# A change to a kernel

A Trainium2 kernel in Tile for eight cores. Each change is traced through the code before it is run; then its result is given, and at the end why.

## The inputs

From the reference program:

~~~python
kernel_name = 'mk_prb_d1_jaxref_r4_306c30'
_drawn_inputs = setup_float32
def setup_float32(seed: int=0):
    np.random.seed(seed)
    _w = jnp.asarray
    def _L0_attn_setup():
        import jax, jax.numpy as jnp
        import numpy as np
        import math
        NH, NKV, D = (32, 8, 128)
        def _alibi_slopes(n):
            cp2 = 2 ** math.floor(math.log2(n))
            base = 2.0 ** (-8.0 / cp2)
            slopes = base ** np.arange(1, cp2 + 1, dtype=np.float32)
            if cp2 != n:
                extra_base = 2.0 ** (-4.0 / cp2)
                extra = extra_base ** np.arange(1, 1 + 2 * (n - cp2), 2, dtype=np.float32)
                slopes = np.concatenate([slopes, extra])
            return slopes.astype(np.float32)
        key = jax.random.key(0)
        k1, k2, k3 = jax.random.split(key, 3)
        B, S, H = (4, 256, 1024)
        qkv_out = NH * D + 2 * NKV * D
        return {'hidden_states': jax.random.normal(k1, (B, S, H), jnp.float32) * 0.02, 'w_qkv': jax.random.normal(k2, (H, qkv_out), jnp.float32) * 0.02, 'w_o': jax.random.normal(k3, (NH * D, H), jnp.float32) * 0.02}
    _L0_attn_in = _L0_attn_setup()
    def _L0_ffn_setup():
        import jax, jax.numpy as jnp
        import numpy as np
        RANKS = (8, 16, 32, 64)
        TOPK = 1
        SCALING = 1.0 / 4
        key = jax.random.key(0)
        ks = jax.random.split(key, 7)
        D_IN, D_OUT, MAX_R, N_RANKS = (1024, 1024, 64, len(RANKS))
        B_, S_ = (4, 512)
        return {'hidden_states': jax.random.normal(ks[0], (B_, S_, D_IN), jnp.float32), 'W': jax.random.normal(ks[1], (D_OUT, D_IN), jnp.float32) * 0.02, 'b': jax.random.normal(ks[2], (D_OUT,), jnp.float32) * 0.02, 'A': jax.random.normal(ks[3], (MAX_R, D_IN), jnp.float32) * 0.02, 'B': jnp.zeros((D_OUT, MAX_R), jnp.float32) + jax.random.normal(ks[4], (D_OUT, MAX_R), jnp.float32) * 0.02, 'gate_w': jax.random.normal(ks[5], (N_RANKS, D_IN), jnp.float32) * 0.02, 'gate_b': jax.random.normal(ks[6], (N_RANKS,), jnp.float32) * 0.02}
    _L0_ffn_in = _L0_ffn_setup()
    _d = {'L0_attn_hidden_states': _L0_attn_in['hidden_states'], 'L0_attn_w_qkv': _L0_attn_in['w_qkv'], 'L0_attn_w_o': _L0_attn_in['w_o'], 'L0_ffn_W': _L0_ffn_in['W'], 'L0_ffn_b': _L0_ffn_in['b'], 'L0_ffn_A': _L0_ffn_in['A'], 'L0_ffn_B': _L0_ffn_in['B'], 'L0_ffn_gate_w': _L0_ffn_in['gate_w'], 'L0_ffn_gate_b': _L0_ffn_in['gate_b']}
    _x0 = _d['L0_attn_hidden_states']
    _d['L0_attn_hidden_states'] = jax.random.normal(jax.random.fold_in(jax.random.key(0), 1), (4, 512, 1024), dtype=_x0.dtype)
    del _x0
    return _d
def setup_float32(seed=0):
    import zlib
    import numpy as np
    out = dict(_drawn_inputs(seed))
    spreads = {}
    factors = {'L0_ffn_b': 3.562, 'L0_ffn_gate_b': 25.518}
    for name, (base, spread) in spreads.items():
        noise = np.random.default_rng([zlib.crc32(name.encode()), seed]).standard_normal(out[name].shape)
        drawn = base * np.exp(spread * noise) if base else spread * noise
        out[name] = jnp.asarray(drawn.astype(out[name].dtype))
    for name, factor in factors.items():
        out[name] = (out[name] * factor).astype(out[name].dtype)
    return out
def setup_inputs():
    return {k: jnp.asarray(v).astype(jnp.bfloat16) for k, v in setup_float32(0).items()}
~~~

## The kernel

This version passes the check below.

~~~python
from contextlib import ExitStack
import ml_dtypes
import numpy as np
import concourse.bass as bass
import concourse.tile as tile
from concourse import mybir
from concourse.libnrt import (
    PhysicalAddress,
    get_dma_mask_from_physical,
    logical_to_physical_core_id,
)
F32 = mybir.dt.float32
I32 = mybir.dt.int32
BF16 = mybir.dt.bfloat16
ALU = mybir.AluOpType
ACTF = mybir.ActivationFunctionType
POOL = mybir.EngineType.Pool
NB, S, H = 4, 512, 1024
NH, D = 16, 128
NG = 4
KC = 8
TB = 4
OH = 512
MASKED = 1.0e30
RL_LO, RL_HI = 1.0e-25, 1.0e25
def input_shard_spec():
    return {
        "L0_attn_hidden_states": (("core_a", "core_b"), None, None),
        "L0_attn_w_o": ("hbm", None),
        "L0_ffn_W": ("hbm", None),
        "L0_ffn_b": ("hbm",),
        "L0_ffn_B": ("hbm", None),
    }
def _dist_table():
    p = np.arange(128)[:, None]
    u = np.arange(512)[None, :]
    rel = 384 + p - u
    return np.where(rel >= 0, np.sqrt(np.maximum(rel, 0)), MASKED).astype(np.float32)
def _decay_table():
    p = np.arange(128)[:, None, None]
    u = np.arange(512)[None, None, :]
    rel = u - p
    base = 2.0 ** (-8.0 / 32)
    s = (base ** np.arange(1, 33, dtype=np.float32)).astype(np.float32)
    t = np.zeros((2, 128, NH, 512), np.float32)
    for r in range(2):
        sl = s[r * NH : (r + 1) * NH][None, :, None]
        t[r] = np.where(rel >= 0, np.exp(-sl * np.sqrt(np.maximum(rel, 0))), 0.0)
    return t.astype(ml_dtypes.bfloat16)
def _slopes():
    base = 2.0 ** (-8.0 / 32)
    s = (base ** np.arange(1, 33, dtype=np.float32)).astype(np.float32)
    t = np.zeros((8, 128, NH), np.float32)
    for r in range(8):
        t[r] = s[(r % 2) * NH : (r % 2) * NH + NH][None, :]
    return t
def _peer(arm, rank):
    first = arm.logical - arm.logical % 8
    phys = logical_to_physical_core_id(first + rank, arm.node_id_4, trn_type="TRN2")
    pa = PhysicalAddress.from_phys(phys, node_id=arm.node_id_4)
    mask = get_dma_mask_from_physical(int(arm) % 128, phys)
    return dict(pid=pa.pnc, routing_id=pa.rid, dma_engine_mask=mask)
def kernel(tc, ins, outs):
    nc = tc.nc
    x_in = ins["L0_attn_hidden_states"]
    wqkv = ins["L0_attn_w_qkv"]
    wo_in = ins["L0_attn_w_o"]
    w_in = ins["L0_ffn_W"]
    b_in = ins["L0_ffn_b"]
    a_in = ins["L0_ffn_A"]
    bb_in = ins["L0_ffn_B"]
    gw_in = ins["L0_ffn_gate_w"]
    gb_in = ins["L0_ffn_gate_b"]
    out = outs[0]
    dist_d = nc.inline_tensor(_dist_table(), name="dist_tab")
    slope_d = nc.inline_tensor(_slopes(), name="slope_tab")
    decay_d = nc.inline_tensor(_decay_table(), name="decay_tab")
    pid = nc.sync.partition_id()
    hh = pid % 2
    pid_act = nc.scalar.partition_id()
    with (
        tc.tile_pool(name="const", bufs=1) as cp,
        tc.tile_pool(name="work", bufs=2) as wp,
        tc.tile_pool(name="ps", bufs=2, space=bass.MemoryType.PSUM) as pp,
        ExitStack() as att,
    ):
        ap = att.enter_context(tc.tile_pool(name="att", bufs=2))
        warm = cp.tile([128, 512], BF16, name="warm")
        nc.vector.memset(warm[:], 0.0)
        wps = pp.tile([128, 512], F32, name="mm")
        for _ in range(12):
            nc.tensor.matmul(wps[:], lhsT=warm[:, :128], rhs=warm[:], start=True, stop=True)
        ident = cp.tile([128, 128], BF16, name="ident")
        nc.gpsimd.memset(ident[:], 0.0)
        nc.gpsimd.affine_select(
            out=ident[:], in_=ident[:], compare_op=ALU.not_equal, fill=1.0, base=0,
            pattern=[[-1, 128]], channel_multiplier=1,
        )
        mhalf = cp.tile([128, 1], F32, name="mhalf")
        nc.gpsimd.memset(mhalf[:], -0.5)
        eps_t = cp.tile([128, 1], F32, name="eps_t")
        nc.vector.memset(eps_t[:], 1.0e-5)
        root = cp.tile([128, 1], F32, name="root")
        nc.scalar.activation(out=root[:], in_=eps_t[:], func=ACTF.Sqrt)
        vt = cp.tile([128, TB, NG, D + 1], BF16, name="vt")
        nc.gpsimd.memset(vt[:, :, :, D : D + 1], 1.0)
        slots = cp.tile([128, TB, 8, OH], BF16, name="slots")
        recv = cp.tile([128, TB, OH], BF16, name="recv")
        xt = []
        for tb in range(TB):
            t = cp.tile([128, H], BF16, name=f"x{tb}", tag="nat", bufs=4)
            xt.append(t)
        def load_x(tb, eng):
            cols = ((0, 512), (512, H)) if tb == 0 else ((0, H),)
            for lo, hi in cols:
                load = eng.dma_start(
                    out=xt[tb][:, lo:hi], in_=x_in[0, tb * 128 : (tb + 1) * 128, lo:hi]
                )
                if eng is nc.sync:
                    tc.keep_in_program_order(load)
        load_x(0, nc.scalar)
        load_x(1, nc.scalar)
        def load_cols(name, src, off, n, parts=1, between=(), **kw):
            pool = kw.pop("pool", cp)
            t = pool.tile([128, KC, n], BF16, name=name, **kw)
            step = KC // parts
            for k in range(0, KC, step):
                load = nc.sync.dma_start(
                    out=t[:, k : k + step, :],
                    in_=src[128 * k : 128 * (k + step), bass.ds(off, n)].rearrange(
                        "(k p) c -> p k c", p=128
                    ),
                )
                if parts > 1:
                    tc.keep_in_program_order(load)
                for tb in between if k == 0 else ():
                    load_x(tb, nc.sync)
            return t
        def load_wq(g):
            return load_cols(
                f"wq{g}", wqkv, hh * 2048 + g * 512, 512, tag="wq", bufs=2, pool=ap
            )
        def load_decay(g):
            t = ap.tile([128, 4, 512], BF16, name=f"dec{g}", tag="dec", bufs=2)
            nc.sync.dma_start(
                out=t[:],
                in_=decay_d[bass.ds(hh, 1), :, 4 * g : 4 * g + 4, :].rearrange(
                    "o p h c -> (o p) h c"
                ),
            )
            return t
        wv = load_cols("wv", wqkv, hh * 512 + 5120, 512, parts=2, between=[2])
        load_x(3, nc.sync)
        wk = load_cols("wk", wqkv, hh * 512 + 4096, 512)
        wq = [load_wq(0)]
        dec = [load_decay(0)]
        gw = cp.tile([4, H], BF16, name="gw")
        nc.sync.dma_start(out=gw[:], in_=gw_in[:, :])
        bt = cp.tile([65, OH], BF16, name="bt")
        nc.sync.dma_start(out=bt[64:65, :], in_=b_in.rearrange("(o c) -> o c", o=1))
        gb16 = cp.tile([128, 4], BF16, name="gb16")
        nc.sync.dma_start(
            out=gb16[:], in_=gb_in.rearrange("(o c) -> o c", o=1).to_broadcast((128, 4))
        )
        xres = cp.tile([128, TB, OH], BF16, name="xres")
        nc.sync.dma_start(
            out=xres[:],
            in_=x_in[0, :, bass.ds(hh * OH, OH)].rearrange("(t p) c -> p t c", p=128),
        )
        wq.append(load_wq(1))
        dec.append(load_decay(1))
        wo_oth = cp.tile([128, NH, OH], BF16, name="wo_oth")
        wo_own = cp.tile([128, NH, OH], BF16, name="wo_own")
        wo_v = wo_in.rearrange("(h p) c -> p h c", p=128)
        nc.sync.dma_start(out=wo_oth[:], in_=wo_v[:, :, bass.ds((1 - hh) * OH, OH)])
        wq.append(load_wq(2))
        dec.append(load_decay(2))
        nc.sync.dma_start(out=wo_own[:], in_=wo_v[:, :, bass.ds(hh * OH, OH)])
        wq.append(load_wq(3))
        dec.append(load_decay(3))
        with tc.collective(
            replica_groups=[list(range(8))],
            shared_outs=[slots[:], recv[:]],
            sems=TB + 8,
        ) as cc:
            xnT = cp.tile([128, KC, S], BF16, name="xnT")
            keep = tc.keep_in_program_order
            rst, shift = {}, {}
            bns = {}
            def stats_half(tb, i):
                if tb not in bns:
                    bns[tb] = wp.tile([128, 2, 6], F32, name="bn")
                keep(nc.vector.bn_stats(
                    out=bns[tb][:, i, :], in_=xt[tb][:, i * 512 : (i + 1) * 512]
                ))
            def stats(tb):
                var = wp.tile([128, 1], F32, name="var")
                rs = rst[tb] = wp.tile([128, 1], F32, name="rs")
                if tb in bns:
                    st = wp.tile([128, 2], F32, name="mv")
                    keep(nc.vector.bn_aggr(out=st[:], in_=bns[tb][:]))
                    keep(nc.vector.tensor_scalar(
                        var[:], st[:, 1:2], 1.0e-5, None, op0=ALU.add
                    ))
                    shift[tb] = (st[:, 0:1], ALU.subtract)
                else:
                    junk = wp.tile([128, H], BF16, name="junk", bufs=1)
                    sm = wp.tile([128, 2], F32, name="sm")
                    keep(nc.scalar.activation(
                        out=junk[:], in_=xt[tb][:], func=ACTF.Copy, scale=-1.0 / H,
                        accum_out=sm[:, 0:1],
                    ))
                    keep(nc.scalar.activation(
                        out=junk[:], in_=xt[tb][:], func=ACTF.Square, bias=sm[:, 0:1],
                        accum_out=sm[:, 1:2],
                    ))
                    shift[tb] = (sm[:, 0:1], ALU.add)
                    keep(nc.scalar.activation(
                        out=rs[:], in_=sm[:, 1:2], func=ACTF.Sqrt, bias=eps_t[:],
                        scale=1.0 / H,
                    ))
                    return
                keep(nc.gpsimd.tensor_tensor(rs[:], var[:], mhalf[:], op=ALU.pow))
            def norm(tb, lo=0, hi=H):
                m, op = shift[tb]
                if tb not in bns:
                    keep(nc.vector.reciprocal(out=rst[tb][:], in_=rst[tb][:]))
                keep(nc.vector.tensor_scalar(
                    xt[tb][:, lo:hi], xt[tb][:, lo:hi], m, rst[tb][:], op0=op, op1=ALU.mult
                ))
            tps = {}
            def xpose(tb):
                if tb:
                    tp = pp.tile([128, KC, 128], BF16, name="pt")
                    tps[tb] = [tp[:, 0:4, :], tp[:, 4:8, :]]
                else:
                    tps[tb] = [pp.tile([128, 4, 128], BF16, name="pt")[:] for _ in range(2)]
                for k in range(KC):
                    keep(nc.tensor.transpose(
                        tps[tb][k // 4][:, k % 4, :], xt[tb][:, k * 128 : (k + 1) * 128],
                        ident[:],
                    ))
            def xcopy(tb):
                c = slice(tb * 128, (tb + 1) * 128)
                keep(nc.vector.tensor_copy(xnT[:, 0:4, c], tps[tb][0]))
                keep(nc.scalar.copy(xnT[:, 4:8, c], tps[tb][1]))
            vps = {}
            def proj_v(tb, ks=range(KC)):
                if tb not in vps:
                    vps[tb] = pp.tile([128, 512], F32, name="mm")
                for k in ks:
                    keep(nc.tensor.matmul(
                        vps[tb][:], lhsT=xnT[:, k, tb * 128 : (tb + 1) * 128],
                        rhs=wv[:, k, :], start=(k == 0), stop=(k == KC - 1),
                    ))
                if KC - 1 in ks:
                    keep(nc.scalar.copy(
                        vt[:, tb, :, 0:D], vps[tb][:].rearrange("p (g d) -> p g d", g=NG)
                    ))
            kt = cp.tile([128, NG, S], BF16, name="kt")
            def proj_k(g, ps, lo, hi):
                order = keep if g == 0 else (lambda ins: ins)
                for k in range(KC):
                    order(nc.tensor.matmul(
                        ps[:, lo:hi], lhsT=wk[:, k, g * 128 : (g + 1) * 128],
                        rhs=xnT[:, k, lo:hi], start=(k == 0), stop=(k == KC - 1),
                    ))
                if hi == S:
                    nc.vector.tensor_copy(kt[:, g, :], ps[:])
            stats_half(0, 0)
            stats_half(0, 1)
            stats(0)
            stats(1)
            norm(0, 0, 512)
            norm(0, 512, H)
            xpose(0)
            xcopy(0)
            norm(1)
            proj_v(0, range(4))
            xpose(1)
            stats_half(2, 0)
            xcopy(1)
            proj_v(0, range(4, KC))
            stats_half(2, 1)
            stats(2)
            stats(3)
            norm(2)
            proj_v(1, range(6))
            xpose(2)
            xcopy(2)
            proj_v(1, range(6, KC))
            proj_v(2, range(4))
            k0 = pp.tile([128, 512], F32, name="s")
            proj_k(0, k0, 0, 256)
            norm(3)
            xpose(3)
            xcopy(3)
            proj_v(2, range(4, KC))
            proj_v(3)
            proj_k(0, k0, 256, S)
            ablk = cp.tile([128, KC, 64], BF16, name="ablk")
            bblk = cp.tile([64, 16, 32], BF16, name="bblk")
            wblk = []
            for c in range(4):
                p = slice(32 * c, 32 * c + 32)
                for a in range(2):
                    nc.sync.dma_start(
                        out=ablk[p, :, 32 * a : 32 * a + 32],
                        in_=a_in[32 * a : 32 * a + 32, :].rearrange(
                            "j (k c i) -> j k c i", c=4, i=32
                        )[:, :, c, :],
                    )
            for c in range(2):
                p = slice(32 * c, 32 * c + 32)
                nc.sync.dma_start(
                    out=bblk[p, :, :],
                    in_=bb_in[:, p].rearrange("(a j) i -> j a i", j=32),
                )
            for k in range(KC):
                if k % 2 == 0:
                    wblk.append(
                        cp.tile([128, 2, 16, 32], BF16, name=f"w{k}", tag="nat", bufs=4)
                    )
                for c in range(4):
                    lo = 128 * k + 32 * c
                    nc.sync.dma_start(
                        out=wblk[-1][32 * c : 32 * c + 32, k % 2, :, :],
                        in_=w_in[:, lo : lo + 32].rearrange("(a j) i -> j a i", j=32),
                    )
            qts = {}
            ot = cp.tile([128, NH, S], BF16, name="ot")
            def proj_q(h):
                g, i = divmod(h, 4)
                ps = pp.tile([128, 512], F32, name="mm")
                for k in range(KC):
                    nc.tensor.matmul(
                        ps[:], lhsT=wq[g][:, k, i * 128 : (i + 1) * 128],
                        rhs=xnT[:, k, :], start=(k == 0), stop=(k == KC - 1),
                    )
                qts[h] = cp.tile([128, S], BF16, name="qt", tag="qt", bufs=4)
                nc.scalar.mul(qts[h][:], ps[:], float(D) ** -0.5)
            rlall = cp.tile([128, NH, TB], F32, name="rlall")
            SEG = {0: (0, 512), 1: (512, 384), 3: (896, 128), 2: (1024, 256)}
            def attn(h):
                g, i = divmod(h, 4)
                es = ap.tile([128, 1280], BF16, name="es")
                for js in ((0,), (1, 3), (2,)):
                    sp = pp.tile([128, 512], F32, name="s")
                    o = 0
                    for j in js:
                        n = 512 - 128 * j
                        nc.tensor.matmul(
                            sp[:, o : o + n], lhsT=kt[:, g, j * 128 : (j + 1) * 128],
                            rhs=qts[h][:, j * 128 :], start=True, stop=True,
                        )
                        o += n
                    lo = SEG[js[0]][0]
                    nc.scalar.activation(
                        out=es[:, lo : lo + o], in_=sp[:, :o], func=ACTF.Exp
                    )
                p = ap.tile([128, 1280], BF16, name="p")
                for j in range(TB):
                    lo, n = SEG[j]
                    nc.vector.tensor_tensor(
                        p[:, lo : lo + n], es[:, lo : lo + n], dec[g][:, i, 0:n],
                        op=ALU.mult,
                    )
                ob = ap.tile([128, TB, D], BF16, name="ob")
                for half in range(2):
                    op = pp.tile([128, 2, D + 1], F32, name="o")
                    for q2 in range(2):
                        qb = 2 * half + q2
                        for j in range(qb + 1):
                            c = SEG[j][0] + (qb - j) * 128
                            nc.tensor.matmul(
                                op[:, q2, :], lhsT=p[:, c : c + 128],
                                rhs=vt[:, j, g, :], start=(j == 0), stop=(j == qb),
                            )
                    rl = rlall[:, h, 2 * half : 2 * half + 2]
                    nc.vector.reciprocal(out=rl, in_=op[:, :, D])
                    nc.vector.tensor_tensor(
                        ob[:, 2 * half : 2 * half + 2, :], op[:, :, 0:D],
                        rl.unsqueeze(2).to_broadcast((128, 2, D)), op=ALU.mult,
                    )
                tp = pp.tile([128, TB, 128], BF16, name="pt")
                for qb in range(TB):
                    nc.tensor.transpose(tp[:, qb, :], ob[:, qb, :], ident[:])
                nc.scalar.copy(ot[:, h, :], tp[:].rearrange("p t c -> p (t c)"))
            def attn_safe(fp):
                dist = fp.tile([128, 512], F32, name="dist")
                nc.sync.dma_start(out=dist[:], in_=dist_d[:, :])
                slope = fp.tile([128, NH], F32, name="slope")
                nc.sync.dma_start(
                    out=slope[:],
                    in_=slope_d[bass.ds(pid, 1), :, :].rearrange("o p h -> (o p) h"),
                )
                for g in range(NG):
                    wqg = load_cols(
                        f"swq{g}", wqkv, hh * 2048 + g * 512, 512, tag="swq", pool=fp
                    )
                    for h in range(4 * g, 4 * g + 4):
                        head_safe(fp, h, wqg, dist, slope)
            def head_safe(fp, h, wqg, dist, slope):
                g, i = divmod(h, 4)
                ps = pp.tile([128, 512], F32, name="mm")
                for k in range(KC):
                    nc.tensor.matmul(
                        ps[:], lhsT=wqg[:, k, i * 128 : (i + 1) * 128],
                        rhs=xnT[:, k, :], start=(k == 0), stop=(k == KC - 1),
                    )
                qn = fp.tile([128, S], BF16, name="qn")
                nc.scalar.mul(qn[:], ps[:], -(float(D) ** -0.5))
                bias = fp.tile([128, 512], F32, name="bias")
                nc.gpsimd.tensor_scalar(
                    bias[:], dist[:], slope[:, h : h + 1], None, op0=ALU.mult
                )
                mn = fp.tile([128, 4], F32, name="mn")
                ls = fp.tile([128, 4], F32, name="ls")
                pq = []
                for qb in range(TB):
                    n = 128 * (qb + 1)
                    sp = pp.tile([128, 512], F32, name="s")
                    nc.tensor.matmul(
                        sp[:, :n], lhsT=qn[:, qb * 128 : (qb + 1) * 128],
                        rhs=kt[:, g, :n], start=True, stop=True,
                    )
                    sb = fp.tile([128, 512], F32, name="sb")
                    nc.vector.tensor_tensor_reduce(
                        out=sb[:, :n], in0=sp[:, :n], in1=bias[:, 512 - n :],
                        scale=1.0, scalar=3.0e38, op0=ALU.add, op1=ALU.min,
                        accum_out=mn[:, qb : qb + 1],
                    )
                    p = fp.tile([128, n], BF16, name=f"p{qb}")
                    nc.scalar.activation(
                        out=p[:, :n], in_=sb[:, :n], func=ACTF.Exp,
                        bias=mn[:, qb : qb + 1], scale=-1.0,
                        accum_out=ls[:, qb : qb + 1],
                    )
                    pq.append(p)
                rl = fp.tile([128, 4], F32, name="rl")
                nc.vector.reciprocal(out=rl[:], in_=ls[:])
                ptt = fp.tile([128, TB, S], BF16, name="ptt")
                for qb in range(TB):
                    n = 128 * (qb + 1)
                    dg = fp.tile([128, 128], BF16, name="dg")
                    nc.gpsimd.tensor_scalar(
                        dg[:], ident[:], rl[:, qb : qb + 1], None, op0=ALU.mult
                    )
                    tp = pp.tile([128, 4, 128], F32, name="pt")
                    for j in range(qb + 1):
                        nc.tensor.matmul(
                            tp[:, j, :], lhsT=pq[qb][:, j * 128 : (j + 1) * 128],
                            rhs=dg[:], start=True, stop=True,
                        )
                    dst = ptt[:, 0 : qb + 1, qb * 128 : (qb + 1) * 128]
                    if qb == 2:
                        nc.scalar.copy(dst, tp[:, 0 : qb + 1, :])
                    else:
                        nc.vector.tensor_copy(dst, tp[:, 0 : qb + 1, :])
                op = pp.tile([128, 512], F32, name="o")
                for j in range(TB):
                    nc.tensor.matmul(
                        op[:, j * 128 :], lhsT=vt[:, j, g, 0:D],
                        rhs=ptt[:, j, j * 128 :], start=(j == 0), stop=(j == TB - 1),
                        skip_group_check=True,
                    )
                nc.scalar.copy(ot[:, h, :], op[:])
            proj_q(0)
            proj_q(1)
            wT = cp.tile([128, KC, OH], BF16, name="wT")
            agT = cp.tile([128, KC, 68], BF16, name="agT")
            haT = cp.tile([65, S], BF16, name="haT")
            def ffn_prep(a):
                keep(nc.vector.transpose(
                    wT[:, 2 * a : 2 * a + 2, :].rearrange("p k o -> p (k o)"),
                    wblk[a][:].rearrange("p k a i -> p (k a i)"),
                ))
            def lora_prep():
                keep(nc.vector.transpose(agT[:, :, 0:64], ablk[:]))
                keep(nc.vector.transpose(
                    bt[0:64, :], bblk[:].rearrange("p a i -> p (a i)")
                ))
                tp = pp.tile([128, KC, 4], BF16, name="pt")
                for k in range(KC):
                    nc.tensor.transpose(
                        tp[:, k, :], gw[:, k * 128 : (k + 1) * 128], ident[:4, :4]
                    )
                nc.vector.tensor_copy(agT[:, :, 64:68], tp[:])
            def lora():
                hf = cp.tile([128, TB, 68], F32, name="hf")
                for tb in range(TB):
                    hp = pp.tile([128, 68], F32, name="pt")
                    for k in range(KC):
                        nc.tensor.matmul(
                            hp[:], lhsT=xnT[:, k, tb * 128 : (tb + 1) * 128],
                            rhs=agT[:, k, :], start=(k == 0), stop=(k == KC - 1),
                        )
                    nc.scalar.copy(hf[:, tb, :], hp[:])
                gbf = cp.tile([128, 4], F32, name="gbf")
                nc.gpsimd.tensor_copy(gbf[:], gb16[:])
                sc = cp.tile([128, TB, 4], F32, name="sc")
                for tb in range(TB):
                    nc.gpsimd.tensor_tensor(
                        sc[:, tb, :], hf[:, tb, 64:68], gbf[:], op=ALU.add
                    )
                pm = cp.tile([128, TB, 4], F32, name="pm")
                mk = cp.tile([128, TB, 3], F32, name="mk")
                v = nc.vector
                v.tensor_tensor(pm[:, :, 0:1], sc[:, :, 0:1], sc[:, :, 1:2], op=ALU.max)
                v.tensor_tensor(pm[:, :, 1:2], pm[:, :, 0:1], sc[:, :, 2:3], op=ALU.max)
                v.tensor_tensor(pm[:, :, 2:3], sc[:, :, 2:3], sc[:, :, 3:4], op=ALU.max)
                v.tensor_tensor(pm[:, :, 3:4], pm[:, :, 2:3], sc[:, :, 1:2], op=ALU.max)
                v.tensor_tensor(mk[:, :, 0:1], pm[:, :, 3:4], sc[:, :, 0:1], op=ALU.is_gt)
                v.tensor_tensor(mk[:, :, 1:2], pm[:, :, 2:3], pm[:, :, 0:1], op=ALU.is_gt)
                v.tensor_tensor(mk[:, :, 2:3], sc[:, :, 3:4], pm[:, :, 1:2], op=ALU.is_gt)
                ha = cp.tile([128, TB, 65], BF16, name="ha")
                nc.gpsimd.memset(ha[:], 1.0)
                for tb in range(TB):
                    v.tensor_copy(ha[:, tb, 0:8], hf[:, tb, 0:8])
                    for i, (lo, hi) in enumerate(((8, 16), (16, 32), (32, 64))):
                        v.tensor_scalar(
                            ha[:, tb, lo:hi], hf[:, tb, lo:hi], mk[:, tb, i : i + 1],
                            None, op0=ALU.mult,
                        )
                tp = pp.tile([65, TB, 128], BF16, name="pt")
                for tb in range(TB):
                    nc.tensor.transpose(tp[:, tb, :], ha[:, tb, :], ident[:])
                nc.vector.tensor_copy(haT[:], tp[:].rearrange("p t c -> p (t c)"))
            for h in range(NH):
                attn(h)
                if h % 4 == 1 and h // 4 + 1 < NG:
                    proj_k(h // 4 + 1, pp.tile([128, 512], F32, name="mm"), 0, S)
                if h + 2 < NH:
                    proj_q(h + 2)
                if 9 <= h <= 12:
                    ffn_prep(h - 9)
                if h == 7:
                    lora_prep()
                if h == 8:
                    lora()
            facc = cp.tile([128, TB, OH], F32, name="facc")
            def ffn(tb):
                c = slice(tb * 128, (tb + 1) * 128)
                ps = pp.tile([128, 512], F32, name="mm")
                nc.tensor.matmul(ps[:], lhsT=haT[:, c], rhs=bt[:], start=True, stop=False)
                for k in range(KC):
                    nc.tensor.matmul(
                        ps[:], lhsT=xnT[:, k, c], rhs=wT[:, k, :],
                        start=False, stop=(k == KC - 1),
                    )
                nc.vector.tensor_tensor(facc[:, tb, :], ps[:], xres[:, tb, :], op=ALU.add)
            good = cp.tile([128, NH * TB], F32, name="good")
            cnt = cp.tile([128, 1], F32, name="cnt")
            one = cp.tile([128, 1], F32, name="one")
            nc.gpsimd.memset(one[:], 1.0)
            rlf = rlall[:].rearrange("p h t -> p (h t)")
            nc.vector.tensor_scalar(good[:], rlf, RL_LO, None, op0=ALU.is_gt)
            nc.vector.scalar_tensor_tensor(
                good[:], rlf, RL_HI, good[:], op0=ALU.is_lt, op1=ALU.mult,
                accum_out=cnt[:],
            )
            cps = pp.tile([1, 1], F32, name="pt")
            nc.tensor.matmul(cps[:], lhsT=cnt[:], rhs=one[:], start=True, stop=True)
            cnt_i = cp.tile([1, 1], I32, name="cnt_i")
            nc.vector.tensor_copy(cnt_i[:], cps[:])
            for tb in range(TB):
                ffn(tb)
            tc.mark_branch_hint_location("safe", "LikelyTaken")
            att.close()
            n_ok = nc.values_load(cnt_i[:], min_val=0, max_val=128 * NH * TB)
            with tc.If(
                n_ok < 128 * NH * TB, preferred_fallthrough_block=True, label="safe"
            ), tc.tile_pool(name="safe", bufs=1) as sp_:
                attn_safe(sp_)
            sendb = cp.tile([128, TB, OH], BF16, name="sendb")
            def oth(tb):
                c = slice(tb * 128, (tb + 1) * 128)
                ps = pp.tile([128, 512], F32, name="mm")
                for h in range(NH):
                    nc.tensor.matmul(
                        ps[:], lhsT=ot[:, h, c], rhs=wo_oth[:, h, :],
                        start=(h == 0), stop=(h == NH - 1),
                    )
                nc.vector.tensor_copy(sendb[:, tb, :], ps[:])
            def own(tb, lo, hi):
                if lo == 0:
                    nc.vector.tensor_tensor(
                        facc[:, tb, :], recv[:, tb, :], facc[:, tb, :], op=ALU.add
                    )
                c = slice(tb * 128, (tb + 1) * 128)
                ps = pp.tile([128, hi - lo], F32, name="mm")
                for h in range(NH):
                    nc.tensor.matmul(
                        ps[:], lhsT=ot[:, h, c], rhs=wo_own[:, h, lo:hi],
                        start=(h == 0), stop=(h == NH - 1),
                    )
                nc.vector.tensor_tensor(
                    slots[:, tb, 0, lo:hi], ps[:], facc[:, tb, lo:hi], op=ALU.add
                )
            half = OH // 2
            pieces = [(0, 0, OH), (1, 0, OH)]
            pieces += [(tb, lo, lo + half) for tb in (2, 3) for lo in (0, half)]
            sem_of = {}
            free = list(cc.sems[TB:])
            for part in pieces:
                near = free.pop(0)
                sem_of[part] = (near, free.pop(0) if part[0] == TB - 1 else near)
            steps = [[0, 1], [pieces[0], 2], [pieces[1], 3], pieces[2:]]
            for step in steps:
                for part in step:
                    if isinstance(part, int):
                        oth(part)
                    else:
                        own(*part)
                for arm in tc.SwitchCoreId([POOL], n=256):
                    r = arm.logical % 8
                    for part in step:
                        if isinstance(part, int):
                            cc.remote_dma(
                                recv[:, part, :], sendb[:, part, :],
                                remote_sem=cc.sems[part], **_peer(arm, r ^ 1),
                            )
                            continue
                        tb, lo, hi = part
                        near, far = sem_of[part]
                        if r:
                            cc.remote_dma(
                                slots[:, tb, r, lo:hi], slots[:, tb, 0, lo:hi],
                                remote_sem=near if r < 4 else far, **_peer(arm, 0),
                            )
                        else:
                            if near is far:
                                cc.wait_inc(
                                    far, 3 * 16 + 4 * 8, acquire=[slots[:, tb, 1:, lo:hi]]
                                )
                                continue
                            cc.wait_inc(near, 3 * 16, acquire=[slots[:, tb, 1:4, lo:hi]])
                            cc.wait_inc(far, 4 * 8, acquire=[slots[:, tb, 4:, lo:hi]])
                for part in step:
                    if isinstance(part, int):
                        cc.wait_inc(cc.sems[part], 16, acquire=[recv[:, part, :]])
            out_v = out.rearrange("b (t p) (h c) -> t p b h c", p=128, h=2)
            for tb, lo, hi in pieces:
                for b0, b1 in ((0, 2), (2, 4)) if tb == TB - 1 else ((0, 4),):
                    for h, (eng, me) in enumerate(((nc.sync, pid), (nc.scalar, pid_act))):
                        eng.dma_start(
                            out=out_v[tb, :, b0:b1, h, lo:hi],
                            in_=slots[:, tb, 2 * b0 + h : 2 * b1 : 2, lo:hi],
                            cond=me == 0,
                        )
~~~

## The check

Each version is built for the chip and then run in the instruction-level simulator with its race detector on. The run must end, and the outputs must be finite and agree with the reference within bounds. A version can fail by a data race, a semaphore race, a deadlock, NaN or inf, wrong values, a read of memory that it has not written, or a refusal by the build. The simulator fills memory that was never written with NaN and refuses most reads of bytes that still belong to an earlier tile. Tile gives a tile its slot at its first write; tiles of one tag take their slots in the order in which the code first writes them, while other ready work may be reordered; a deadlock over slots is found when the kernel is built. The race detector takes semaphore waits and drains, with what follows from them, as order. Queue order serves between TensorE's matmuls and transposes, except in the row-tile case below; on another engine it does not order a compute instruction's write after an earlier compute instruction's read, whatever the distance. It also counts as data races, when nothing orders them, two engines on one PSUM bank and 32-partition quadrant, reads included; two matmuls from different row tiles of one tiling mode into one bank and quadrant; and two Pool instructions in which different Q7 cores both read or both write the same 16 partitions, the cores being counted from each operand's start partition. A wait on an engine's compute instruction covers its earlier compute instructions. Most reads of SBUF or PSUM bytes last written under another tensor's name are refused, padding included.

## Change 1, to the kernel above

~~~diff
--- before.py
+++ after.py
@@ -102,10 +102,10 @@
         nc.vector.memset(eps_t[:], 1.0e-5)
         root = cp.tile([128, 1], F32, name="root")
         nc.scalar.activation(out=root[:], in_=eps_t[:], func=ACTF.Sqrt)
-        vt = cp.tile([128, TB, NG, D + 1], BF16, name="vt")
-        nc.gpsimd.memset(vt[:, :, :, D : D + 1], 1.0)
+        vt = cp.tile([128, TB, NG, D], BF16, name="vt")
         slots = cp.tile([128, TB, 8, OH], BF16, name="slots")
         recv = cp.tile([128, TB, OH], BF16, name="recv")
+        sendb = cp.tile([128, TB, OH], BF16, name="sendb")
         xt = []
         for tb in range(TB):
             t = cp.tile([128, H], BF16, name=f"x{tb}", tag="nat", bufs=4)
@@ -204,14 +204,14 @@
                     ))
                     shift[tb] = (st[:, 0:1], ALU.subtract)
                 else:
-                    junk = wp.tile([128, H], BF16, name="junk", bufs=1)
+                    junk = sendb[:, 0:2, :].rearrange("p t c -> p (t c)")
                     sm = wp.tile([128, 2], F32, name="sm")
                     keep(nc.scalar.activation(
-                        out=junk[:], in_=xt[tb][:], func=ACTF.Copy, scale=-1.0 / H,
+                        out=junk, in_=xt[tb][:], func=ACTF.Copy, scale=-1.0 / H,
                         accum_out=sm[:, 0:1],
                     ))
                     keep(nc.scalar.activation(
-                        out=junk[:], in_=xt[tb][:], func=ACTF.Square, bias=sm[:, 0:1],
+                        out=junk, in_=xt[tb][:], func=ACTF.Square, bias=sm[:, 0:1],
                         accum_out=sm[:, 1:2],
                     ))
                     shift[tb] = (sm[:, 0:1], ALU.add)
@@ -255,7 +255,7 @@
                     ))
                 if KC - 1 in ks:
                     keep(nc.scalar.copy(
-                        vt[:, tb, :, 0:D], vps[tb][:].rearrange("p (g d) -> p g d", g=NG)
+                        vt[:, tb, :, :], vps[tb][:].rearrange("p (g d) -> p g d", g=NG)
                     ))
             kt = cp.tile([128, NG, S], BF16, name="kt")
             def proj_k(g, ps, lo, hi):
@@ -339,7 +339,10 @@
                     )
                 qts[h] = cp.tile([128, S], BF16, name="qt", tag="qt", bufs=4)
                 nc.scalar.mul(qts[h][:], ps[:], float(D) ** -0.5)
-            rlall = cp.tile([128, NH, TB], F32, name="rlall")
+            sums = {}
+            cnt = cp.tile([128, NG], F32, name="cnt")
+            ones = cp.tile([128, 32], BF16, name="ones")
+            nc.gpsimd.memset(ones[:], 1.0)
             SEG = {0: (0, 512), 1: (512, 384), 3: (896, 128), 2: (1024, 256)}
             def attn(h):
                 g, i = divmod(h, 4)
@@ -365,27 +368,42 @@
                         p[:, lo : lo + n], es[:, lo : lo + n], dec[g][:, i, 0:n],
                         op=ALU.mult,
                     )
-                ob = ap.tile([128, TB, D], BF16, name="ob")
-                for half in range(2):
-                    op = pp.tile([128, 2, D + 1], F32, name="o")
-                    for q2 in range(2):
-                        qb = 2 * half + q2
-                        for j in range(qb + 1):
-                            c = SEG[j][0] + (qb - j) * 128
-                            nc.tensor.matmul(
-                                op[:, q2, :], lhsT=p[:, c : c + 128],
-                                rhs=vt[:, j, g, :], start=(j == 0), stop=(j == qb),
-                            )
-                    rl = rlall[:, h, 2 * half : 2 * half + 2]
-                    nc.vector.reciprocal(out=rl, in_=op[:, :, D])
-                    nc.vector.tensor_tensor(
-                        ob[:, 2 * half : 2 * half + 2, :], op[:, :, 0:D],
-                        rl.unsqueeze(2).to_broadcast((128, 2, D)), op=ALU.mult,
-                    )
-                tp = pp.tile([128, TB, 128], BF16, name="pt")
-                for qb in range(TB):
-                    nc.tensor.transpose(tp[:, qb, :], ob[:, qb, :], ident[:])
-                nc.scalar.copy(ot[:, h, :], tp[:].rearrange("p t c -> p (t c)"))
+                t = sums[h] = ap.tile([128, S], BF16, name="sum", bufs=6)
+                nc.gpsimd.tensor_copy(t[:, 0:128], p[:, 0:128])
+                nc.vector.tensor_tensor(
+                    t[:, 128:], p[:, 128:512], p[:, 512:896], op=ALU.add
+                )
+                nc.vector.tensor_tensor(t[:, 256:], t[:, 256:], p[:, 1024:1280], op=ALU.add)
+                nc.vector.tensor_tensor(t[:, 384:], t[:, 384:], p[:, 896:1024], op=ALU.add)
+                op = pp.tile([128, S], F32, name="o")
+                for j in range(TB):
+                    lo, n = SEG[j]
+                    nc.tensor.matmul(
+                        op[:, j * 128 :], lhsT=vt[:, j, g, :], rhs=p[:, lo : lo + n],
+                        start=(j == 0), stop=(j == TB - 1), skip_group_check=True,
+                    )
+                nc.scalar.copy(ot[:, h, :], op[:])
+            def row_sums(g):
+                lp = pp.tile([128, S], F32, name="pt")
+                for i in range(4):
+                    keep(nc.tensor.matmul(
+                        lp[32 * i : 32 * i + 32, :], lhsT=ones[:], rhs=sums[4 * g + i][:],
+                        start=True, stop=True, skip_group_check=True,
+                    ))
+                rl = ap.tile([128, S], BF16, name="rl")
+                with nc.allow_low_precision("softmax normalisation factor"):
+                    nc.vector.reciprocal(out=rl[:], in_=lp[:])
+                ok = ap.tile([128, S], BF16, name="ok", bufs=1)
+                nc.vector.tensor_scalar(ok[:], rl[:], RL_LO, None, op0=ALU.is_gt)
+                nc.vector.scalar_tensor_tensor(
+                    ok[:], rl[:], RL_HI, ok[:], op0=ALU.is_lt, op1=ALU.mult,
+                    accum_out=cnt[:, g : g + 1],
+                )
+                for i in range(4):
+                    h = 4 * g + i
+                    rb = ap.tile([128, S], BF16, name="rb")
+                    nc.gpsimd.partition_broadcast(rb[:], rl[32 * i : 32 * i + 1, :])
+                    nc.vector.tensor_tensor(ot[:, h, :], ot[:, h, :], rb[:], op=ALU.mult)
             def attn_safe(fp):
                 dist = fp.tile([128, 512], F32, name="dist")
                 nc.sync.dma_start(out=dist[:], in_=dist_d[:, :])
@@ -460,7 +478,7 @@
                 op = pp.tile([128, 512], F32, name="o")
                 for j in range(TB):
                     nc.tensor.matmul(
-                        op[:, j * 128 :], lhsT=vt[:, j, g, 0:D],
+                        op[:, j * 128 :], lhsT=vt[:, j, g, :],
                         rhs=ptt[:, j, j * 128 :], start=(j == 0), stop=(j == TB - 1),
                         skip_group_check=True,
                     )
@@ -528,6 +546,8 @@
                 nc.vector.tensor_copy(haT[:], tp[:].rearrange("p t c -> p (t c)"))
             for h in range(NH):
                 attn(h)
+                if h % 4 == 0 and h:
+                    row_sums(h // 4 - 1)
                 if h % 4 == 1 and h // 4 + 1 < NG:
                     proj_k(h // 4 + 1, pp.tile([128, 512], F32, name="mm"), 0, S)
                 if h + 2 < NH:
@@ -549,30 +569,28 @@
                         start=False, stop=(k == KC - 1),
                     )
                 nc.vector.tensor_tensor(facc[:, tb, :], ps[:], xres[:, tb, :], op=ALU.add)
-            good = cp.tile([128, NH * TB], F32, name="good")
-            cnt = cp.tile([128, 1], F32, name="cnt")
             one = cp.tile([128, 1], F32, name="one")
             nc.gpsimd.memset(one[:], 1.0)
-            rlf = rlall[:].rearrange("p h t -> p (h t)")
-            nc.vector.tensor_scalar(good[:], rlf, RL_LO, None, op0=ALU.is_gt)
-            nc.vector.scalar_tensor_tensor(
-                good[:], rlf, RL_HI, good[:], op0=ALU.is_lt, op1=ALU.mult,
-                accum_out=cnt[:],
-            )
             cps = pp.tile([1, 1], F32, name="pt")
-            nc.tensor.matmul(cps[:], lhsT=cnt[:], rhs=one[:], start=True, stop=True)
             cnt_i = cp.tile([1, 1], I32, name="cnt_i")
-            nc.vector.tensor_copy(cnt_i[:], cps[:])
             for tb in range(TB):
                 ffn(tb)
+                if tb == 0:
+                    row_sums(NG - 1)
+                if tb == 1:
+                    for g in range(NG):
+                        nc.tensor.matmul(
+                            cps[:], lhsT=cnt[:, g : g + 1], rhs=one[:],
+                            start=(g == 0), stop=(g == NG - 1),
+                        )
+                    nc.vector.tensor_copy(cnt_i[:], cps[:])
             tc.mark_branch_hint_location("safe", "LikelyTaken")
             att.close()
-            n_ok = nc.values_load(cnt_i[:], min_val=0, max_val=128 * NH * TB)
+            n_ok = nc.values_load(cnt_i[:], min_val=0, max_val=128 * S * NG)
             with tc.If(
-                n_ok < 128 * NH * TB, preferred_fallthrough_block=True, label="safe"
+                n_ok < 128 * S * NG, preferred_fallthrough_block=True, label="safe"
             ), tc.tile_pool(name="safe", bufs=1) as sp_:
                 attn_safe(sp_)
-            sendb = cp.tile([128, TB, OH], BF16, name="sendb")
             def oth(tb):
                 c = slice(tb * 128, (tb + 1) * 128)
                 ps = pp.tile([128, 512], F32, name="mm")
~~~

### Trace

1. The hunks, in order.
 - `vt` loses its ones column; its gpsimd memset goes. `sendb` is declared early in `cp`.
 - `junk` becomes a view of `sendb[:, 0:2, :]`, 1024 bf16 columns.
 - `proj_v` copies into `vt[:, tb, :, :]`.
 - `rlall` goes; `sums`, `cnt` [128,4] and `ones` [128,32] arrive.
 - `attn` sums p into tag `sum` (6 slots) and writes `ot` unnormalised from bank tag `o`; `ob` and its transposes go.
 - `row_sums(g)` is new: PSUM tag `pt`, tiles `rl`, `ok`, `rb`, and Pool `partition_broadcast`.
 - `attn_safe` uses the full `vt`; `row_sums` is called at h = 4, 8, 12 and in `ffn` trip 0.
 - The count moves to `cps` in trip 1, with limit 128·512·4 = 262144.

2. `sendb` as junk: could a stale write meet `oth`? `stats(1)` and `stats(3)` write it on ScalarE; `oth` writes the same tile much later, through DVE. The name is one tile, so the WAW dependency is tracked. `oth(0)` to `oth(3)` write every row before `cc.remote_dma` reads it. Closed by `nc.vector.tensor_copy(sendb[:, tb, :], ps[:])`.

3. Do the segment sums match? Segment 0 is queries 0–511; 1 is p[512:896], queries 128–511; 3 is p[896:1024], queries 384–511; 2 is p[1024:1280], queries 256–511. The three adds start at t columns 128, 256 and 384 with widths 384, 256 and 128. The Pool copy fills 0–127. All 512 columns are written before the row-sum matmul.

4. The AV product: `lhsT=vt[:, j, g, :]` is keys × 128 and rhs is keys × n, so the output is d × queries, the layout of `ot`. At j=0 `start` clears one bank and writes 512 columns; j=1, 2, 3 add at 128, 256 and 384. The output is 2048 B, one bank.

5. Row sums in PSUM: four matmuls write 32 partitions each at 0, 32, 64 and 96 of one bank, with `start=True`. Does one clear another? The Trainium skill's PSUM page gives the zero region as bank × written quadrants, so each clears only its own. K is 128 throughout, so these are column tiles, not row tiles. DVE reads `lp` after the tracked dependency. The PSUM tags are still mm, s, pt and o, two banks each: eight.

6. The count: `ones` repeats each head's sum over 32 partitions, so `ok` is 128 × 512 per group and `accum_out` is at most 512 per partition. Four accumulating matmuls sum to 262144, exact in fp32. `cnt` columns 0–3 are written by `row_sums(0..3)`; group 3 runs at tb=0, before the matmuls at tb=1. bf16 covers 1e-25 to 1e25. `cps` is first written after group 3's `lp`, so `pt` order is sound.

7. The slots of `sum`: at h=4 heads 0–4 hold five of six; after `row_sums(0)` four become free. h=8 and h=12 repeat this; heads 12–15 remain for trip 0. No cycle appears. `rb` has two slots: broadcast 2 waits for multiply 0, and broadcast 3 for multiply 1.

8. Space is tight. In `cp`: warm 1024, ident 256, vt 4096, slots 32768, recv 4096, sendb 4096, nat 8192, wv and wk 16384, gw 2048, bt 1024, xres 4096, wo 32768, xnT 8192, kt 4096, ablk and bblk 2048, qt 4096, ot 16384, ones 64, wT 8192, agT 1088, haT 1024, hf 1088, ha 520, facc 8192, small tiles 236: 166068. In `ap`: wq 16384, dec 8192, es 5120, p 5120, sum 6144, rl 2048, ok 1024, rb 2048: 46080. `wp` holds 144. The sum is 212292; rounding each slot to 32 B adds about 476, giving 212768 against 208 KiB = 212992. It fits by some 224 bytes, if 32 B is the rounding.

9. New operands: `partition_broadcast` and `tensor_copy` on Pool touch only SBUF. DVE reads `lp` as its one PSUM input. The bf16 reciprocal sits under `allow_low_precision`; `accum_out` is fp32. Whether the builder takes a broadcast source at partitions 32, 64 and 96 is not printed.

10. Pool neighbours. At h=4 the Pool queue holds `nc.gpsimd.tensor_copy(t[:, 0:128], p[:, 0:128])` for head 4, then the four broadcasts. The copy starts at partition 0, so core 2 reads partitions 32–47. Broadcast 1 reads `rl[32 * i : 32 * i + 1, :]` at start partition 32; cores counted from that start make it core 0 reading in the block 32–47. The two have different cores reading the same 16 partitions, which the check counts as a race unless ordered.

11. What orders them? Broadcast 1 waits for the reciprocal, which waits for the matmuls on `sums[0..3]`. Those cover the Pool copies of heads 0–3, not of head 4, whose only reader is the matmul of `row_sums(1)`. The DVE adds of head 4 touch `t[:, 128:]`, so they do not wait for that copy. `rb` slot 1 is fresh in group 0, so broadcast 1 has no wait on multiply 0. Issue order on Pool does not help: the GPSIMD page of the Trainium skill says consecutive Pool instructions are not a barrier between cores.

12. Other broadcasts: 2 waits for multiply 0, which waited on broadcast 0, and a wait covers earlier Pool work, so it comes after head 4's copy. In groups 1 and 2, broadcast 1 waits for multiply 3 of the previous group, issued before heads 8 and 12, so the gap recurs. Head 5's copy follows `p` on DVE after the multiplies if program order holds.

13. Weighing. The arithmetic, PSUM and guard close. The space closes narrowly. The riskiest access is `partition_broadcast(rb[:], rl[32 * i : 32 * i + 1, :])` at i=1 beside head 4's Pool copy, for which no printed line gives a semaphore order. Whether Tile adds a wait for differing core maps is not printed. The likeliest first failure is a data race between these Pool instructions; a build refusal over space or the broadcast's source partition ranks next.

Verdict before the run: it fails with a data race (chance of passing: 42 in 100).

### Result

The version passed the check.

## Why change 1 passed

A near version was refused by the build:

~~~text
ValueError: Not enough space for pool "att" with 46 kb per partition, max_allocated=0 in MemoryType.SB. There was 43.0625 kb per partition left
Pool allocated at kernel.py:106
~~~

From that version to this one:

~~~diff
--- before.py
+++ after.py
@@ -106,4 +106,5 @@
         slots = cp.tile([128, TB, 8, OH], BF16, name="slots")
         recv = cp.tile([128, TB, OH], BF16, name="recv")
+        sendb = cp.tile([128, TB, OH], BF16, name="sendb")
         xt = []
         for tb in range(TB):
@@ -204,12 +205,12 @@
                     shift[tb] = (st[:, 0:1], ALU.subtract)
                 else:
-                    junk = wp.tile([128, H], BF16, name="junk", bufs=1)
+                    junk = sendb[:, 0:2, :].rearrange("p t c -> p (t c)")
                     sm = wp.tile([128, 2], F32, name="sm")
                     keep(nc.scalar.activation(
-                        out=junk[:], in_=xt[tb][:], func=ACTF.Copy, scale=-1.0 / H,
+                        out=junk, in_=xt[tb][:], func=ACTF.Copy, scale=-1.0 / H,
                         accum_out=sm[:, 0:1],
                     ))
                     keep(nc.scalar.activation(
-                        out=junk[:], in_=xt[tb][:], func=ACTF.Square, bias=sm[:, 0:1],
+                        out=junk, in_=xt[tb][:], func=ACTF.Square, bias=sm[:, 0:1],
                         accum_out=sm[:, 1:2],
                     ))
@@ -393,5 +394,5 @@
                 with nc.allow_low_precision("softmax normalisation factor"):
                     nc.vector.reciprocal(out=rl[:], in_=lp[:])
-                ok = ap.tile([128, S], BF16, name="ok")
+                ok = ap.tile([128, S], BF16, name="ok", bufs=1)
                 nc.vector.tensor_scalar(ok[:], rl[:], RL_LO, None, op0=ALU.is_gt)
                 nc.vector.scalar_tensor_tensor(
@@ -591,5 +592,4 @@
             ), tc.tile_pool(name="safe", bufs=1) as sp_:
                 attn_safe(sp_)
-            sendb = cp.tile([128, TB, OH], BF16, name="sendb")
             def oth(tb):
                 c = slice(tb * 128, (tb + 1) * 128)
~~~

The place most likely to break is SBUF space. The near version's `att` asked for 46 KiB: `wq` 16384, `dec` 8192, `es` 5120, `p` 5120, `sum` 6144, and `rl`, `ok`, `rb` 2048 each make 47104 bytes. The message left 43.0625 KiB, 44096 bytes.

Two edits close the gap. `ok = ap.tile([128, S], BF16, name="ok", bufs=1)` cuts the demand to 46080. `junk = sendb[:, 0:2, :].rearrange("p t c -> p (t c)")` removes a 2048-byte slot from `wp`, so 46144 bytes should remain: 64 to spare. Neither edit suffices alone. The rule is the builder's message: a pool must fit what earlier pools leave.

The borrowed bytes are safe. Nothing reads `junk`; only `accum_out` is used. All of `sendb` is rewritten by `nc.vector.tensor_copy(sendb[:, tb, :], ps[:])` before it is sent, under the same tile name, so Tile tracks the write order. One `ok` slot only makes the next group's compare follow the previous group's last use, both on VectorE.

The four matmuls of `row_sums` clear separate quadrants, by the zero region that the Trainium skill's PSUM page gives.

The trace in hindsight. Step 13 went wrong. Step 11 found no printed wait between head 4's `nc.gpsimd.tensor_copy(t[:, 0:128], p[:, 0:128])` and broadcast 1, and step 13 made that the likeliest failure. Step 13 itself said that it is not printed whether Tile adds a wait for differing core maps, and still forecast the race. Step 10's count of cores is not at fault: the check counts them from each operand's start partition, and the step calls the pair a race only if it is unordered. Tile is responsible for the waits between these Pool instructions here, so a missing explicit wait is weak evidence of a missing order. The run reported no race; what ordered or exempted the pair is not shown, and the pass does not settle the chip.

Step 8's byte list recounts correctly to 212292 and its conclusion held. Its margin of 224 is too wide: the message implies 64, so 160 bytes lie outside its sum or its assumed limit.

To carry over. When a change adds tiles to a nearly full SBUF, sum each pool as slots times bytes, and check that any scratch aliased onto a later buffer is never read and is fully rewritten under the same tile before use. Do not forecast a Pool race under Tile from the mere absence of a printed wait.
